# A change to a kernel

A Trainium2 kernel in raw Bass. Each change is traced through the code before it is run; then its result is given, and at the end why.

## The inputs

From the reference program:

~~~python
kernel_name = 'mk_conv_preact_d1_conv_nchw256_988218'
_drawn_inputs = setup_inputs
def setup_inputs(seed: int = 0):
    np.random.seed(seed)
    _w = jnp.asarray
    def _rec_inputs():
        import jax
        import jax.numpy as jnp
        _gk = jax.random.key(seed)
        x = -0.000125 + 0.9999 * jax.random.normal(jax.random.fold_in(_gk, 1), (8, 256, 128, 128), jnp.float32)
        return x
    x = _rec_inputs()
    def _L0_conv_setup():
        import jax, jax.numpy as jnp
        import numpy as np
        B, C, H, W = (8, 256, 128, 128)
        HEADS = 16
        HEADC = C // HEADS
        EPS = 1e-05
        def _layernorm(x, w, b):
            mean = jnp.mean(x, axis=-1, keepdims=True)
            std = jnp.std(x, axis=-1, keepdims=True, ddof=1)
            return (x - mean) / (std + EPS) * w + b
        key = jax.random.key(seed)
        k1, k2 = jax.random.split(key)
        x = jax.random.normal(k1, (B, C, H, W), dtype=jnp.float32)
        w_qkv = jax.random.normal(k2, (3 * C, C), dtype=jnp.float32) * (1.0 / np.sqrt(C))
        b_qkv = jnp.zeros((3 * C,), dtype=jnp.float32)
        kln_w = jnp.ones((HEADS, HEADC), dtype=jnp.float32)
        kln_b = jnp.zeros((HEADS, HEADC), dtype=jnp.float32)
        vln_w = jnp.ones((HEADS, HEADC), dtype=jnp.float32)
        vln_b = jnp.zeros((HEADS, HEADC), dtype=jnp.float32)
        return {'x': x, 'w_qkv': w_qkv, 'b_qkv': b_qkv, 'kln_w': kln_w, 'kln_b': kln_b, 'vln_w': vln_w, 'vln_b': vln_b}
    _L0_conv_all = _L0_conv_setup()
    _L0_conv_in = {k: v for k, v in _L0_conv_all.items() if k in ('w_qkv', 'b_qkv', 'kln_w', 'kln_b', 'vln_w', 'vln_b', )}
    del _L0_conv_all
    return {
        "x": x,
        "L0_conv_w_qkv": _L0_conv_in["w_qkv"],
        "L0_conv_b_qkv": _L0_conv_in["b_qkv"],
        "L0_conv_kln_w": _L0_conv_in["kln_w"],
        "L0_conv_kln_b": _L0_conv_in["kln_b"],
        "L0_conv_vln_w": _L0_conv_in["vln_w"],
        "L0_conv_vln_b": _L0_conv_in["vln_b"],
    }
def setup_inputs(seed=0):
    import zlib
    import numpy as np
    out = dict(_drawn_inputs(seed))
    spreads = {'L0_conv_b_qkv': (0.0, 0.1),
     'L0_conv_kln_w': (1.0, 0.2),
     'L0_conv_kln_b': (0.0, 0.1),
     'L0_conv_vln_w': (1.0, 0.2),
     'L0_conv_vln_b': (0.0, 0.1)}
    factors = {}
    for name, (base, spread) in spreads.items():
        noise = np.random.default_rng([zlib.crc32(name.encode()), seed]).standard_normal(out[name].shape)
        drawn = base * np.exp(spread * noise) if base else spread * noise
        out[name] = jnp.asarray(drawn.astype(out[name].dtype))
    for name, factor in factors.items():
        out[name] = (out[name] * factor).astype(out[name].dtype)
    return out
~~~

## The kernel

This version passes the check below. Parts that the changes do not touch are left out, as marked.

~~~python
from contextlib import ExitStack
import concourse.bass as bass
from concourse import mybir
B, C, H, W = 8, 256, 128, 128
N = H * W
HEADS, D = 16, 16
J = D - 1
P = 128
HALVES = C // P
NG = 32
GROUP = C // NG
PAIR = 2 * 3 * D
PAIRS = HEADS // 2
GN_EPS, LN_EPS = 1e-5, 1e-5
KV = 2 * HEADS * J
TILE = 128
GT = 2
STEP = TILE * GT
UNIT = 2 * STEP
SLOT = 2 * UNIT
ISTEPS = N // STEP
IUNITS = N // UNIT
STEPS = B * ISTEPS
PACK = 32
LAG = 5
SHIFT = ISTEPS + LAG
ACC = 3
RING = 72
FREE = 8
KVS = 3
XAS = 3
XSS = 3
OUTS = 3
STATS_OVER = 53
AGGR = STATS_OVER
MEAN = AGGR + 3
FOLD = 10
Y_SCALE = 64.0
W_SCALE = 1024.0
M_SCALE = 2048.0
TINY = 1e-30
C_MASK, C_AVG, C_KEPT = 0, 128, 256
C_HEL, C_QG, C_EG, C_QL, C_EL = 256, 316, 348, 380, 508
C_WIDTH = 636
fp32 = mybir.dt.float32
fp16 = mybir.dt.float16
ALU = mybir.AluOpType
ACT = mybir.ActivationFunctionType
AX = mybir.AxisListType
RMAX = bass.bass_isa.ReduceOp.max
def build(nc, x, w_qkv, b_qkv, kln_w, kln_b, vln_w, vln_b, consts, out):
# ... lines 52 to 54 left out
    with ctx:
        def sb(name, shape, dt):
            return ctx.enter_context(nc.sbuf_tensor(name, shape, dt))
        def sem(name):
            return ctx.enter_context(nc.semaphore(name))
# ... lines 60 to 63 left out
        kv = sb("kv", [P, KVS, GT, 2 * HEADS, D], fp32)
# ... lines 65 to 68 left out
        w_hi = sb("w_hi", [P, HALVES, KV], fp16)
        w_lo = sb("w_lo", [P, HALVES, KV], fp16)
        bias = sb("bias", [P, KV], fp32)
# ... lines 72 to 74 left out
        g_mat = sb("g_mat", [P, 2, C + 1], fp32)
        l_mat = sb("l_mat", [P, 2, P], fp32)
# ... lines 77 to 86 left out
        gn_eps = sb("gn_eps", [P, 1], fp32)
        gl_max = sb("gl_max", [P, 4], fp32)
        gl_scale = sb("gl_scale", [P, 4], fp32)
        gl_inv = sb("gl_inv", [P, 4], fp32)
        row_scale = sb("row_scale", [P, 2], fp32)
        gmean = sb("gmean", [P, 2, HALVES], fp32)
        x_scale = sb("x_scale", [P, 2, HALVES], fp32)
        y_scale = sb("y_scale", [P, 2, HALVES], fp32)
# ... lines 95 to 101 left out
        words = ring[:, :, :, :, :].rearrange("p s l a t -> p (s l a t)").bitcast(fp32)
        room = words[:, 0:FREE * 2 * STEP]
        at = [0]
        def setup_room(rows, width):
            at[0] += width
            assert at[0] <= FREE * 2 * STEP
            return room[0:rows, at[0] - width:at[0]]
        tab2 = setup_room(P, C_WIDTH - C_KEPT)
        wt = setup_room(PAIR, PAIRS * (C + 1)).rearrange("p (t n) -> p t n", t=PAIRS)
        ones = setup_room(1, P)
        brow = setup_room(1, KV)
        klw = setup_room(PAIR, PAIRS)
        klb = setup_room(PAIR, PAIRS)
        lk = setup_room(PAIR, PAIRS * 32).rearrange("p (t n) -> p t n", t=PAIRS)
        vlw = setup_room(P, C)
        vlb = setup_room(P, C)
        wmax = setup_room(P, 3 * 32).rearrange("p (a n) -> p a n", a=3)
        amax = setup_room(P, 32)
        alpha = setup_room(P, 32)
        w0 = C_WIDTH - C_KEPT
        ws = room[:, w0:w0 + KV]
        prod = ctx.enter_context(nc.psum_tensor("prod", [P, 4, 512], fp32))
        blend = ctx.enter_context(nc.psum_tensor("blend", [P, 2, 512], fp32))
        acc = ctx.enter_context(nc.psum_tensor("acc", [P, 512], fp32))
        small = ctx.enter_context(nc.psum_tensor("small", [P, 512], fp32))
        hel = tab2[0:PAIR, C_HEL - C_KEPT:C_HEL - C_KEPT + 60].rearrange("p (v x) -> p v x", v=2)
        avg = tab[:, C_AVG:C_AVG + P]
        mask = tab[:, C_MASK:C_MASK + P]
        consts_in = sem("consts_in")
        setup_cleared = sem("setup_cleared")
        setup_ident = sem("setup_ident")
        setup_w = sem("setup_w")
        setup_g = sem("setup_g")
        setup_lk = sem("setup_lk")
        setup_amax = sem("setup_amax")
        setup_wmax = sem("setup_wmax")
        setup_brow = sem("setup_brow")
        setup_rows = sem("setup_rows")
        setup_scale = sem("setup_scale")
        setup_done = sem("setup_done")
        act_setup = sem("act_setup")
        first_in = [sem(f"first_in{i}") for i in range(N // SLOT)]
        xa_in = [sem(f"xa_in{i}") for i in range(XAS)]
        xs_in = [sem(f"xs_in{i}") for i in range(XSS)]
        stored = [sem(f"stored{i}") for i in range(OUTS)]
        stats_done = sem("stats_done")
        chan_ready = sem("chan_ready")
        group_sum = sem("group_sum")
        std_ready = sem("std_ready")
        scale_ready = sem("scale_ready")
        normed = sem("normed")
        hi_ready = sem("hi_ready")
        split_ready = sem("split_ready")
# ... lines 155 to 176 left out
        dve_step = sem("dve_step")
        block = ctx.enter_context(nc.Block())
        def first_slot(i):
            at = (FREE + 4 * i) * 2 * STEP
            return words[:, at:at + HALVES * SLOT].rearrange("p (a t) -> p a t", a=HALVES)
        def unit_x(v):
            if v < IUNITS:
                return first_slot(v // 2)[:, :, (v % 2) * UNIT:(v % 2 + 1) * UNIT]
            return xa[:, v % XAS, :, :]
        def step_x(s):
            return unit_x(s // 2)[:, :, (s % 2) * STEP:(s % 2 + 1) * STEP]
        def y_hi(s):
            return ring[:, s % RING, 0, :, :]
        def y_lo(s):
            return ring[:, s % RING, 1, :, :]
        def loads_of(v):
            return v // XAS - (IUNITS + (v - IUNITS) % XAS) // XAS + 1
        def chunks(j):
            n = 2 * IUNITS
            return range(n * min(j, STATS_OVER) // STATS_OVER, n * min(j + 1, STATS_OVER) // STATS_OVER)
        @block.sync
        def _(sp):
            for i in range(N // SLOT):
                sp.dma_start(first_slot(i), x_v[0, :, :, i * SLOT:(i + 1) * SLOT]).then_inc(first_in[i], 16)
            def load_unit(v):
                if v - XAS >= IUNITS:
                    sp.wait_ge(split_ready, 2 * (v - XAS) + 2)
                b, u = v // IUNITS, v % IUNITS
                sp.dma_start(xa[:, v % XAS, :, :], x_v[b, :, :, u * UNIT:(u + 1) * UNIT])\
                  .then_inc(xa_in[v % XAS], 16)
            def load_chunk(b, c):
                n = (b - 1) * 2 * IUNITS + c
                if n >= XSS:
                    sp.wait_ge(stats_done, 2 * IUNITS + n - XSS + 1)
                sp.dma_start(xs[:, n % XSS, :], x_v[b, :, c % 2, c // 2 * UNIT:(c // 2 + 1) * UNIT])\
                  .then_inc(xs_in[n % XSS], 16)
            def store(k):
                b, u, half = k // ISTEPS, k % ISTEPS // 2, k % 2
                sp.wait_ge(evacuated, k + 1)
                sp.dma_start(out_v[b, :, half, u * UNIT:(u + 1) * UNIT], o_sb[:, k % OUTS, :])\
                  .then_inc(stored[k % OUTS], 16)
            sp.wait_ge(setup_done, 1)
            for c in range(XSS):
                load_chunk(1, c)
            for s in range(STEPS + SHIFT):
                v = (s + 6) // 2
                if s % 2 == 0 and IUNITS <= v < B * IUNITS:
                    load_unit(v)
                b, j = (s + 2) // ISTEPS, (s + 2) % ISTEPS
                if b + 1 < B:
                    for c in chunks(j):
                        if b > 0 or c >= XSS:
                            load_chunk(b + 1, c)
                if s >= SHIFT:
                    store(s - SHIFT)
            for i in range(OUTS):
                sp.wait_ge(stored[i], 16 * len(range(i, STEPS, OUTS)))
        @block.gpsimd
        def _(pool):
            nc.gpsimd.memset(klw, 0.0)
            nc.gpsimd.memset(klb, 0.0).then_inc(setup_cleared, 1)
            nc.gpsimd.memset(ident[:, :], 1.0).then_inc(setup_cleared, 1)
            pool.wait_ge(setup_cleared, 2)
            nc.gpsimd.affine_select(ident[:, :], ident[:, :], [[-1, P]], ALU.is_equal, 0.0, base=0,
                                    channel_multiplier=1).then_inc(setup_ident, 1)
            pool.wait_ge(setup_wmax, 1)
            nc.gpsimd.partition_all_reduce(amax, wmax[:, 0, :], P, RMAX).then_inc(setup_amax, 1)
            def low(s):
                pool.wait_ge(hi_ready, s + 1)
                nc.gpsimd.tensor_tensor(y_lo(s), step_x(s), y_hi(s), ALU.subtract).then_inc(split_ready, 1)
            def sigmas(s):
                pool.wait_ge(sigma_ready, s + 1)
                i = s % KVS
                nc.gpsimd.tensor_tensor(kv[:, i, :, :, J], sigma[:, i, :, :],
                                        eps_h[:, None, :].to_broadcast([P, GT, 2 * HEADS]),
                                        ALU.add).then_inc(pool_sig, 1)
                pool.wait_ge(pool_sig, s + 1)
                nc.gpsimd.tensor_tensor(sig_kv[:, i, :, :], kv[:, i, :, 0:HEADS, J],
                                        kv[:, i, :, HEADS:, J], ALU.mult).then_inc(sig_kv_ready, 1)
            def scale_v(s):
                pool.wait_ge(inv_ready, s + 1)
                i = s % KVS
                v = kv[:, i, :, HEADS:, :]
                nc.gpsimd.tensor_tensor(v, v, inv_kv[:, i, :, :, None].to_broadcast([P, GT, HEADS, D]),
                                        ALU.mult).then_inc(v_scaled, 1)
            low(0)
            low(1)
            for w in range(STEPS + 1):
                if w >= 1:
                    sigmas(w - 1)
                if w + 2 < STEPS:
                    low(w + 2)
                if w >= 1:
                    scale_v(w - 1)
        @block.scalar
        def _(act):
            act.dma_start(tab[:, :], consts[:, 0:C_KEPT]).then_inc(consts_in, 16)
            act.dma_start(tab2, consts[:, C_KEPT:]).then_inc(consts_in, 16)
            with nc.allow_non_contiguous_dma(reason="small parameters"):
                act.dma_start(wt[:, :, 0:C], w_qkv.rearrange("(t p) c -> p t c", p=PAIR)).then_inc(consts_in, 16)
                act.dma_start(wt[:, :, C:C + 1], b_qkv.rearrange("(t p one) -> p t one", p=PAIR, one=1)).then_inc(consts_in, 16)
                act.dma_start(vlw, vln_w.rearrange("(one h) d -> one (h d)", one=1).to_broadcast([P, C])).then_inc(consts_in, 16)
                act.dma_start(vlb, vln_b.rearrange("(one h) d -> one (h d)", one=1).to_broadcast([P, C])).then_inc(consts_in, 16)
                act.wait_ge(setup_cleared, 1)
                for row in range(2):
                    q0 = row * 3 * D
                    act.dma_start(klw[q0:q0 + D, :], kln_w.rearrange("(t r) d -> r d t", r=2)[row]).then_inc(consts_in, 16)
                    act.dma_start(klb[q0:q0 + D, :], kln_b.rearrange("(t r) d -> r d t", r=2)[row]).then_inc(consts_in, 16)
            act.wait_ge(setup_g, 1)
            nc.scalar.activation(g_mat[:, 0, :], blend[:, 0, 0:C + 1], ACT.Copy).then_inc(act_setup, 1)
            nc.scalar.activation(g_mat[:, 1, :], blend[:, 1, 0:C + 1], ACT.Copy).then_inc(act_setup, 1)
            def group_std(b):
                act.wait_ge(group_sum, 2 * b + 2)
                nc.scalar.activation(x_scale[:, b % 2, :], small[:, 0:HALVES], ACT.Sqrt,
                                     scale=1.0 / Y_SCALE ** 2, bias=gn_eps[:, 0:1]).then_inc(std_ready, 1)
            def normalise(v, a):
                b = v // IUNITS
                if v % IUNITS == 0 and a == 0:
                    act.wait_ge(scale_ready, b + 1)
                if v >= IUNITS:
                    act.wait_ge(xa_in[v % XAS], 16 * loads_of(v))
                t = unit_x(v)[:, a, :]
                nc.scalar.activation(t, t, ACT.Identity, scale=y_scale[:, b % 2, a:a + 1],
                                     bias=y_shift[:, b % 2, a:a + 1]).then_inc(normed, 1)
            def high(s):
                act.wait_ge(normed, 2 * (s // 2) + 2)
                if FREE <= s < RING:
                    act.wait_ge(split_ready, s - FREE + 4)
                if s >= RING:
                    act.wait_ge(mixed, (s - RING) // 2 * 2 + 2)
                nc.scalar.activation(y_hi(s), step_x(s), ACT.Copy).then_inc(hi_ready, 1)
            def squares(s):
                act.wait_ge(biased, s + 1)
                if s >= 1:
                    act.wait_ge(summed, s)
                nc.scalar.activation(sq[:, :].rearrange("p (t h j) -> p t h j", t=GT, j=J),
                                     kv[:, s % KVS, :, :, 0:J], ACT.Square).then_inc(squared, 1)
            def roots(s):
                act.wait_ge(summed, s + 1)
                t = sigma[:, s % KVS, :, :]
                nc.scalar.activation(t, t, ACT.Sqrt, scale=1.0 / (D - 1)).then_inc(sigma_ready, 1)
            def evacuate(k):
                b, half = k // ISTEPS, k % 2
                if k % ISTEPS == 0:
                    act.wait_ge(shift_ready, b + 1)
                if k >= OUTS:
                    act.wait_ge(stored[k % OUTS], 16 * (k // OUTS))
                act.wait_ge(mixed, k + 1)
                nc.scalar.activation(o_sb[:, k % OUTS, :], blend[:, half, :], ACT.Identity,
                                     scale=out_scale[:, b % 2, half:half + 1],
                                     bias=shift[:, b % 2, half:half + 1]).then_inc(evacuated, 1)
            def copy_u(b):
                act.wait_ge(u_prod, b + 1)
                nc.scalar.activation(u_mat[:, :, 0:C], small[:, :].rearrange("p (g c) -> p g c", g=2),
                                     ACT.Copy).then_inc(u_ready, 1)
                nc.scalar.activation(u_mat[:, :, C:C + 1], acc[:, 2 * P:2 * P + 2].rearrange("p (g c) -> p g c", g=2),
                                     ACT.Copy).then_inc(u_ready, 1)
            group_std(0)
            normalise(0, 0)
            normalise(0, 1)
            high(0)
            high(1)
            normalise(1, 0)
            normalise(1, 1)
            high(2)
            normalise(2, 0)
            for w in range(STEPS + SHIFT - 1):
                b, j = w // ISTEPS, w % ISTEPS
                v, a = ((w + 5) // 2, 0) if w % 2 else ((w + 4) // 2, 1)
                if v < B * IUNITS:
                    normalise(v, a)
                if w < STEPS:
                    squares(w)
# ... lines 350 to 360 left out
        def _(dve):
            count = [0]
            def own(ins):
                count[0] += 1
                ins.then_inc(dve_step, 1)
                dve.wait_ge(dve_step, count[0])
            def first_stats(slots):
                for i in slots:
                    dve.wait_ge(first_in[i], 16)
                    for half in range(HALVES):
                        for h in range(SLOT // UNIT):
                            dve.bn_stats(stats[:, half, 2 * i + h, :],
                                         first_slot(i)[:, half, h * UNIT:(h + 1) * UNIT]).then_inc(stats_done, 1)
            dve.memset(ones, 1.0)
            dve.memset(acc[:, :], 0.0)
            dve.wait_ge(consts_in, 16 * 10)
            qg = tab2[0:PAIR, C_QG - C_KEPT:C_QG - C_KEPT + 32]
            eg = tab2[0:PAIR, C_EG - C_KEPT:C_EG - C_KEPT + 32]
            for t in range(PAIRS):
                own(dve.tensor_scalar(lk[:, t, :], qg, klw[:, t:t + 1], None, ALU.mult))
            for t in range(PAIRS):
                ins = dve.scalar_tensor_tensor(lk[:, t, :], eg, klb[:, t:t + 1], lk[:, t, :], ALU.mult, ALU.add)
            ins.then_inc(setup_lk, 1)
            for g in range(2):
                w_g, b_g = vlw[:, g * P:(g + 1) * P], vlb[:, g * P:(g + 1) * P]
                own(dve.tensor_tensor(l_mat[:, g, :], tab2[:, C_QL - C_KEPT:C_QL - C_KEPT + P], w_g, ALU.mult))
                own(dve.tensor_tensor(b_g, tab2[:, C_EL - C_KEPT:C_EL - C_KEPT + P], b_g, ALU.mult))
                own(dve.tensor_tensor(l_mat[:, g, :], l_mat[:, g, :], b_g, ALU.add))
            first_stats(range(0, 3))
            dve.wait_ge(setup_w, 1)
            dve.tensor_copy(brow, prod[0:1, 2, 0:KV]).then_inc(setup_brow, 1)
            first_stats(range(3, 4))
            dve.wait_ge(setup_w, 2)
            for i, bank in enumerate((0, 1, 3)):
                own(dve.tensor_reduce(wmax[:, i, :], prod[:, bank, 0:KV].rearrange("p (h j) -> p h j", j=J),
                                      AX.X, ALU.max, apply_absolute_value=True))
            own(dve.tensor_tensor(wmax[:, 0, :], wmax[:, 0, :], wmax[:, 1, :], ALU.max))
            dve.tensor_tensor(wmax[:, 0, :], wmax[:, 0, :], wmax[:, 2, :], ALU.max).then_inc(setup_wmax, 1)
            dve.wait_ge(act_setup, 2)
            own(dve.tensor_reduce(gl_max[:, 0:2], g_mat[:, :, 0:C], AX.X, ALU.max, apply_absolute_value=True))
            dve.tensor_reduce(gl_max[:, 2:4], l_mat[:, :, :], AX.X, ALU.max, apply_absolute_value=True).then_inc(setup_rows, 1)
            first_stats(range(4, 6))
            dve.wait_ge(setup_scale, 1)
            own(dve.tensor_scalar(gl_scale[:, :], small[:, 0:4], float(N), TINY, ALU.mult, ALU.max))
            own(dve.reciprocal(gl_inv[:, :], gl_scale[:, :]))
            for g in range(2):
                own(dve.tensor_scalar(g_mat[:, g, :], g_mat[:, g, :], gl_inv[:, g:g + 1], None, ALU.mult))
                own(dve.tensor_scalar(l_mat[:, g, :], l_mat[:, g, :], gl_inv[:, 2 + g:3 + g], None, ALU.mult))
            own(dve.tensor_tensor(row_scale[:, :], gl_scale[:, 0:2], gl_scale[:, 2:4], ALU.mult))
            dve.wait_ge(setup_amax, 1)
            own(dve.tensor_scalar(amax, amax, TINY, None, ALU.max))
            own(dve.reciprocal(alpha, amax))
            own(dve.tensor_scalar(eps_h[:, :], alpha, LN_EPS * W_SCALE * Y_SCALE, None, ALU.mult))
            own(dve.tensor_scalar(alpha, alpha, W_SCALE, None, ALU.mult))
            heads = alpha[:, :, None].to_broadcast([P, 2 * HEADS, J])
            for a in range(HALVES):
                own(dve.tensor_tensor(ws.rearrange("p (h j) -> p h j", j=J),
                                      prod[:, a, 0:KV].rearrange("p (h j) -> p h j", j=J), heads, ALU.mult))
                own(dve.tensor_copy(w_hi[:, a, :], ws))
                own(dve.tensor_tensor(w_lo[:, a, :], ws, w_hi[:, a, :], ALU.subtract))
            own(dve.tensor_tensor(ws.rearrange("p (h j) -> p h j", j=J),
                                  prod[:, 3, 0:KV].rearrange("p (h j) -> p h j", j=J), heads, ALU.mult))
            own(dve.tensor_scalar(bias[:, :], ws, Y_SCALE, None, ALU.mult))
            dve.memset(gn_eps[:, :], GN_EPS / Y_SCALE ** 2).then_inc(setup_done, 1)
            def chunk_stats(b, c):
                n = (b - 1) * 2 * IUNITS + c
                dve.wait_ge(xs_in[n % XSS], 16 * (n // XSS + 1))
                dve.bn_stats(stats[:, c % 2, c // 2, :], xs[:, n % XSS, :]).then_inc(stats_done, 1)
            def channel_stats(b, a):
                if a == 0:
                    dve.wait_ge(stats_done, 2 * IUNITS * (b + 1))
                ins = dve.bn_aggr(chan[:, a, :], stats[:, a, :, :])
                if a == HALVES - 1:
                    ins.then_inc(chan_ready, 1)
            def group_mean(b):
                dve.wait_ge(group_sum, 2 * b + 1)
                own(dve.tensor_copy(gmean[:, b % 2, :], small[:, 0:HALVES]))
                own(dve.tensor_tensor(dev[:, :], chan[:, :, 0], gmean[:, b % 2, :], ALU.subtract))
                own(dve.tensor_tensor(dev2[:, :], dev[:, :], dev[:, :], ALU.mult))
                dve.tensor_tensor(dev[:, :], dev2[:, :], chan[:, :, 1], ALU.add).then_inc(chan_ready, 1)
            def group_scale(b):
                i = b % 2
                dve.wait_ge(std_ready, b + 1)
                own(dve.reciprocal(y_scale[:, i, :], x_scale[:, i, :]))
                dve.scalar_tensor_tensor(y_shift[:, i, :], gmean[:, i, :], -1.0, y_scale[:, i, :],
                                         ALU.mult, ALU.mult).then_inc(scale_ready, 1)
            def fold_rows(b):
                i = b % 2
# ... lines 449 to 458 left out
                dve.tensor_scalar(s_mat[:, 0, :], ident[:, :], f_row[:, 0:1], None, ALU.mult)
                dve.tensor_scalar(s_mat[:, 1, :], ident[:, :], f_row[:, 1:2], None, ALU.mult).then_inc(fold_ready, 1)
            def fold(b):
                dve.wait_ge(fold_prod, b + 1)
                dve.tensor_tensor(l_sc[:, :, :], l_mat[:, :, :],
                                  small[:, 0:2 * P].rearrange("p (g c) -> p g c", g=2), ALU.mult)
                dve.tensor_scalar(d_mat[:, 0, :], ident[:, :], d_row[:, 0:1], None, ALU.mult)
                dve.tensor_scalar(d_mat[:, 1, :], ident[:, :], d_row[:, 1:2], None, ALU.mult).then_inc(folded, 1)
            def add_bias(s):
                if s >= KVS:
                    dve.wait_ge(kv_done, s - KVS + 1)
                dve.wait_ge(projected, s + 1)
                dve.tensor_tensor(
                    kv[:, s % KVS, :, :, 0:J],
                    prod[:, 2 * (s % 2):2 * (s % 2) + 2, 0:KV].rearrange("p t (h j) -> p t h j", j=J),
                    bias[:, :].rearrange("p (h j) -> p h j", j=J)[:, None, :, :].to_broadcast([P, GT, 2 * HEADS, J]),
                    ALU.add).then_inc(biased, 1)
            def sum_squares(s):
                dve.wait_ge(squared, s + 1)
                dve.tensor_reduce(sigma[:, s % KVS, :, :],
                                  sq[:, :].rearrange("p (t h j) -> p t h j", t=GT, j=J),
                                  AX.X, ALU.add).then_inc(summed, 1)
            def invert(s):
                dve.wait_ge(sig_kv_ready, s + 1)
                dve.reciprocal(inv_kv[:, s % KVS, :, :], sig_kv[:, s % KVS, :, :]).then_inc(inv_ready, 1)
            def read_sums(b):
                dve.wait_ge(kv_done, ISTEPS * (b + 1))
                dve.tensor_tensor(s_mat[:, :, :], acc[:, 0:2 * P].rearrange("p (g c) -> p g c", g=2),
                                  mask[:, None, :].to_broadcast([P, 2, P]), ALU.mult).then_inc(s_ready, 1)
            def split_m(b):
                dve.wait_ge(m_prod, b + 1)
                hi = m_hi[:, b % 2, :, :, :].rearrange("p g a c -> p (g a c)")
                lo = m_lo[:, b % 2, :, :, :].rearrange("p g a c -> p (g a c)")
                own(dve.tensor_scalar(hi, small[:, :], M_SCALE, None, ALU.mult))
                dve.scalar_tensor_tensor(lo, small[:, :], M_SCALE, hi, ALU.mult, ALU.subtract).then_inc(m_ready, 1)
            def out_shift(b):
                i = b % 2
                dve.wait_ge(shift_prod, b + 1)
                own(dve.tensor_tensor(shift[:, i, :], small[:, 0:HALVES], total[:, i, :], ALU.mult))
                dve.tensor_tensor(shift[:, i, :], shift[:, i, :], gmean[:, i, :], ALU.add).then_inc(shift_ready, 1)
            first_stats(range(6, N // SLOT))
            for a in range(HALVES):
                channel_stats(0, a)
            group_mean(0)
            group_scale(0)
            for w in range(STEPS + 4):
                b, j = w // ISTEPS, w % ISTEPS
                if w < STEPS:
                    add_bias(w)
                if 1 <= w <= STEPS:
                    invert(w - 1)
                if j == 1 and b >= 1:
# ... lines 511 to 531 left out
        def _(pe):
            pe.wait_ge(consts_in, 16 * 10)
            pe.wait_ge(setup_lk, 1)
            for t in range(PAIRS):
                for a in range(HALVES):
                    o = prod[:, a, 0:KV].rearrange("p (v x) -> p v x", v=2)[:, :, 30 * t:30 * t + 30]
                    pe.matmul(o, wt[:, t, a * P:(a + 1) * P], hel, start=True, stop=True)
                o = prod[0:1, 2, 0:KV].rearrange("p (v x) -> p v x", v=2)[:, :, 30 * t:30 * t + 30]
                ins = pe.matmul(o, wt[:, t, C:C + 1], hel, start=True, stop=True)
            ins.then_inc(setup_w, 1)
            for t in range(PAIRS):
                r = 32 * (t % 4)
                ins = pe.matmul(blend[r:r + 32, t // 4, 0:C + 1], lk[:, t, :], wt[:, t, :], start=True, stop=True)
            ins.then_inc(setup_g, 1)
            pe.wait_ge(setup_brow, 1)
            pe.matmul(prod[:, 3, 0:KV], ones, brow, start=True, stop=True).then_inc(setup_w, 1)
            pe.wait_ge(setup_rows, 1)
            pe.matmul(small[:, 0:4], mask, gl_max[:, :], start=True, stop=True).then_inc(setup_scale, 1)
            pe.wait_ge(setup_ident, 1)
            pe.wait_ge(setup_done, 1)
            def mean_over_group(b):
                pe.wait_ge(chan_ready, 2 * b + 1)
                pe.matmul(small[:, 0:HALVES], avg, chan[:, :, 0], start=True, stop=True).then_inc(group_sum, 1)
            def square_over_group(b):
                pe.wait_ge(chan_ready, 2 * b + 2)
                pe.matmul(small[:, 0:HALVES], avg, dev[:, :], start=True, stop=True).then_inc(group_sum, 1)
            def project(s, t):
                if t == 0:
                    pe.wait_ge(split_ready, s + 1)
                    if s >= 2:
                        pe.wait_ge(biased, s - 1)
                o = prod[:, 2 * (s % 2) + t, 0:KV]
                tok = slice(t * TILE, (t + 1) * TILE)
                for a in range(HALVES):
                    hi, lo = y_hi(s)[:, a, tok], y_lo(s)[:, a, tok]
                    pe.matmul(o, hi, w_hi[:, a, :], start=a == 0, stop=False)
                    pe.matmul(o, hi, w_lo[:, a, :], start=False, stop=False)
                    ins = pe.matmul(o, lo, w_hi[:, a, :], start=False, stop=a == HALVES - 1)
                if t == GT - 1:
                    ins.then_inc(projected, 1)
            def accumulate(s):
                pe.wait_ge(v_scaled, s + 1)
# ... lines 574 to 577 left out
                for t in range(GT):
                    for g in range(2):
                        for r in range(0, P, PACK):
                            h = 8 * g + r // D
                            ins = pe.matmul(acc[r:r + PACK, g * P + r:g * P + r + PACK],
# ... lines 583 to 586 left out
                                            skip_group_check=True)
                ins.then_inc(kv_done, 1)
            def mix(k):
                b, u, half = k // ISTEPS, k // 2, k % 2
# ... lines 591 to 595 left out
                for a in range(HALVES):
# ... lines 597 to 599 left out
                    ins = pe.matmul(blend[:, half, :], m_lo[:, b % 2, half, a, :], hi, start=False,
                                    stop=a == HALVES - 1)
                ins.then_inc(mixed, 1)
            def spread_rows(b):
                pe.wait_ge(fold_ready, b + 1)
                for g in range(2):
                    ins = pe.matmul(small[:, g * P:(g + 1) * P], mask, s_mat[:, g, :], start=True, stop=True)
                ins.then_inc(fold_prod, 1)
            def multiply_u(b):
                pe.wait_ge(s_ready, b + 1)
                for g in range(2):
                    pe.matmul(small[:, g * C:(g + 1) * C], s_mat[:, g, :], g_mat[:, g, 0:C], start=True, stop=True)
                for g in range(2):
                    ins = pe.matmul(acc[:, 2 * P + g:2 * P + g + 1], s_mat[:, g, :], g_mat[:, g, C:C + 1],
                                    start=True, stop=True, skip_group_check=True)
                ins.then_inc(u_prod, 1)
            def multiply_m(b):
                pe.wait_ge(u_ready, 2 * (b + 1))
                pe.wait_ge(folded, b + 1)
                for g in range(2):
                    for a in range(HALVES):
                        o = small[:, g * C + a * P:g * C + (a + 1) * P]
                        ins = pe.matmul(o, u_mat[:, g, a * P:(a + 1) * P], l_sc[:, g, :], start=True, stop=a != g)
                        if a == g:
                            ins = pe.matmul(o, ident[:, :], d_mat[:, g, :], start=False, stop=True)
                ins.then_inc(m_prod, 1)
            def multiply_shift(b):
                pe.wait_ge(m_ready, b + 1)
                for g in range(2):
                    ins = pe.matmul(small[:, g:g + 1], l_sc[:, g, :], u_mat[:, g, C:C + 1], start=True, stop=True)
                ins.then_inc(shift_prod, 1)
            mean_over_group(0)
            square_over_group(0)
            for s in range(STEPS + SHIFT):
                b, j = s // ISTEPS, s % ISTEPS
                if s >= SHIFT:
                    mix(s - SHIFT)
                if b + 1 < B and j == MEAN:
                    mean_over_group(b + 1)
                if b + 1 < B and j == MEAN + 1:
# ... lines 640 to 675 left out
_INS = ["x", "L0_conv_w_qkv", "L0_conv_b_qkv", "L0_conv_kln_w", "L0_conv_kln_b", "L0_conv_vln_w", "L0_conv_vln_b"]
def kernel(**inputs):
# ... lines 678 to 683 left out
    for name in _INS:
        a = _np.ascontiguousarray(inputs[name])
        arrays[f"in_{name}"] = a
        args.append(nc.dram_tensor(f"in_{name}", a.shape, _mybir.dt.from_np(a.dtype), kind="ExternalInput").ap())
    tables = _tables()
    arrays["in_tables"] = tables
    args.append(nc.dram_tensor("in_tables", tables.shape, fp32, kind="ExternalInput").ap())
    args.append(nc.dram_tensor("out_0", (B, C, H, W), fp32, kind="ExternalOutput").ap())
# ... lines 692 to 695 left out
~~~

## The check

Each version is built for the chip and then run in the instruction-level simulator with its race detector on. The run must end, and the outputs must be finite and agree with the reference within bounds. A version can fail by a data race, a semaphore race, a deadlock, NaN or inf, wrong values, a read of memory that it has not written, or a refusal by the build. The simulator fills memory that was never written with NaN and refuses most reads of bytes that still belong to an earlier tile. The race detector takes semaphore waits and drains, with what follows from them, as order. Queue order serves between TensorE's matmuls and transposes, except in the row-tile case below; on another engine it does not order a compute instruction's write after an earlier compute instruction's read, whatever the distance. It also counts as data races, when nothing orders them, two engines on one PSUM bank and 32-partition quadrant, reads included; two matmuls from different row tiles of one tiling mode into one bank and quadrant; and two Pool instructions in which different Q7 cores both read or both write the same 16 partitions, the cores being counted from each operand's start partition. A wait on an engine's compute instruction covers its earlier compute instructions. Most reads of SBUF or PSUM bytes last written under another tensor's name are refused, padding included.

## Change 1, to the kernel above

~~~diff
--- before.py
+++ after.py
@@ -119,7 +119,10 @@
         amax = setup_room(P, 32)
         alpha = setup_room(P, 32)
         w0 = C_WIDTH - C_KEPT
-        ws = room[:, w0:w0 + KV]
+        ws = room[:, w0:w0 + 3 * KV].rearrange("p (i n) -> p i n", i=3)
+        lk2 = kv[0:PAIR, 0, :, :, :].rearrange("p a h j -> p (a h j)")[:, 0:PAIRS * 32]\
+            .rearrange("p (t n) -> p t n", t=PAIRS)
+        l_mat2 = kv[:, 1, :, :, :].rearrange("p a h j -> p (a h j)")[:, 0:2 * P].rearrange("p (g c) -> p g c", g=2)
         prod = ctx.enter_context(nc.psum_tensor("prod", [P, 4, 512], fp32))
         blend = ctx.enter_context(nc.psum_tensor("blend", [P, 2, 512], fp32))
         acc = ctx.enter_context(nc.psum_tensor("acc", [P, 512], fp32))
@@ -130,6 +133,17 @@
         consts_in = sem("consts_in")
         setup_cleared = sem("setup_cleared")
         setup_ident = sem("setup_ident")
+        setup_lkw = sem("setup_lkw")
+        setup_lkb = sem("setup_lkb")
+        setup_lw = sem("setup_lw")
+        setup_lb = sem("setup_lb")
+        setup_l = sem("setup_l")
+        setup_copied = sem("setup_copied")
+        setup_alpha = sem("setup_alpha")
+        setup_ws = sem("setup_ws")
+        setup_hi = sem("setup_hi")
+        setup_lo = sem("setup_lo")
+        setup_inv = sem("setup_inv")
         setup_w = sem("setup_w")
         setup_g = sem("setup_g")
         setup_lk = sem("setup_lk")
@@ -138,7 +152,6 @@
         setup_brow = sem("setup_brow")
         setup_rows = sem("setup_rows")
         setup_scale = sem("setup_scale")
-        setup_done = sem("setup_done")
         act_setup = sem("act_setup")
         first_in = [sem(f"first_in{i}") for i in range(N // SLOT)]
         xa_in = [sem(f"xa_in{i}") for i in range(XAS)]
@@ -197,6 +210,8 @@
         @block.sync
         def _(sp):
             for i in range(N // SLOT):
+                if i == 1:
+                    sp.wait_ge(consts_in, 16 * 10)
                 sp.dma_start(first_slot(i), x_v[0, :, :, i * SLOT:(i + 1) * SLOT]).then_inc(first_in[i], 16)
             def load_unit(v):
                 if v - XAS >= IUNITS:
@@ -215,7 +230,6 @@
                 sp.wait_ge(evacuated, k + 1)
                 sp.dma_start(out_v[b, :, half, u * UNIT:(u + 1) * UNIT], o_sb[:, k % OUTS, :])\
                   .then_inc(stored[k % OUTS], 16)
-            sp.wait_ge(setup_done, 1)
             for c in range(XSS):
                 load_chunk(1, c)
             for s in range(STEPS + SHIFT):
@@ -233,14 +247,45 @@
                 sp.wait_ge(stored[i], 16 * len(range(i, STEPS, OUTS)))
         @block.gpsimd
         def _(pool):
+            nc.gpsimd.memset(ones, 1.0)
             nc.gpsimd.memset(klw, 0.0)
             nc.gpsimd.memset(klb, 0.0).then_inc(setup_cleared, 1)
             nc.gpsimd.memset(ident[:, :], 1.0).then_inc(setup_cleared, 1)
             pool.wait_ge(setup_cleared, 2)
             nc.gpsimd.affine_select(ident[:, :], ident[:, :], [[-1, P]], ALU.is_equal, 0.0, base=0,
                                     channel_multiplier=1).then_inc(setup_ident, 1)
+            pool.wait_ge(consts_in, 16 * 10)
+            qg = tab2[0:PAIR, C_QG - C_KEPT:C_QG - C_KEPT + 32]
+            eg = tab2[0:PAIR, C_EG - C_KEPT:C_EG - C_KEPT + 32]
+            wide = [PAIR, PAIRS, 32]
+            nc.gpsimd.tensor_tensor(lk, qg[:, None, :].to_broadcast(wide), klw[:, :, None].to_broadcast(wide),
+                                    ALU.mult).then_inc(setup_lkw, 1)
+            nc.gpsimd.tensor_tensor(lk2, eg[:, None, :].to_broadcast(wide), klb[:, :, None].to_broadcast(wide),
+                                    ALU.mult).then_inc(setup_lkb, 1)
+            pool.wait_ge(setup_lkw, 1)
+            pool.wait_ge(setup_lkb, 1)
+            nc.gpsimd.tensor_tensor(lk, lk, lk2, ALU.add).then_inc(setup_lk, 1)
+            ql = tab2[:, C_QL - C_KEPT:C_QL - C_KEPT + P]
+            el = tab2[:, C_EL - C_KEPT:C_EL - C_KEPT + P]
+            wide = [P, 2, P]
+            nc.gpsimd.tensor_tensor(l_mat[:, :, :], ql[:, None, :].to_broadcast(wide),
+                                    vlw.rearrange("p (g c) -> p g c", g=2), ALU.mult).then_inc(setup_lw, 1)
+            nc.gpsimd.tensor_tensor(l_mat2, el[:, None, :].to_broadcast(wide),
+                                    vlb.rearrange("p (g c) -> p g c", g=2), ALU.mult).then_inc(setup_lb, 1)
+            pool.wait_ge(setup_lw, 1)
+            pool.wait_ge(setup_lb, 1)
+            nc.gpsimd.tensor_tensor(l_mat[:, :, :], l_mat[:, :, :], l_mat2, ALU.add).then_inc(setup_l, 1)
             pool.wait_ge(setup_wmax, 1)
             nc.gpsimd.partition_all_reduce(amax, wmax[:, 0, :], P, RMAX).then_inc(setup_amax, 1)
+            pool.wait_ge(setup_alpha, 1)
+            pool.wait_ge(setup_copied, 3)
+            for i in range(3):
+                w = ws[:, i, :].rearrange("p (h j) -> p h j", j=J)
+                nc.gpsimd.tensor_tensor(w, w, alpha[:, :, None].to_broadcast([P, 2 * HEADS, J]),
+                                        ALU.mult).then_inc(setup_ws, 1)
+            for a in range(HALVES):
+                pool.wait_ge(setup_hi, a + 1)
+                nc.gpsimd.tensor_tensor(w_lo[:, a, :], ws[:, a, :], w_hi[:, a, :], ALU.subtract).then_inc(setup_lo, 1)
             def low(s):
                 pool.wait_ge(hi_ready, s + 1)
                 nc.gpsimd.tensor_tensor(y_lo(s), step_x(s), y_hi(s), ALU.subtract).then_inc(split_ready, 1)
@@ -282,9 +327,19 @@
                     q0 = row * 3 * D
                     act.dma_start(klw[q0:q0 + D, :], kln_w.rearrange("(t r) d -> r d t", r=2)[row]).then_inc(consts_in, 16)
                     act.dma_start(klb[q0:q0 + D, :], kln_b.rearrange("(t r) d -> r d t", r=2)[row]).then_inc(consts_in, 16)
+            act.wait_ge(setup_w, 1)
+            nc.scalar.activation(brow, prod[0:1, 2, 0:KV], ACT.Copy).then_inc(setup_brow, 1)
             act.wait_ge(setup_g, 1)
             nc.scalar.activation(g_mat[:, 0, :], blend[:, 0, 0:C + 1], ACT.Copy).then_inc(act_setup, 1)
             nc.scalar.activation(g_mat[:, 1, :], blend[:, 1, 0:C + 1], ACT.Copy).then_inc(act_setup, 1)
+            nc.scalar.activation(ws[:, 0, :], prod[:, 0, 0:KV], ACT.Copy).then_inc(setup_copied, 1)
+            nc.scalar.activation(ws[:, 1, :], prod[:, 1, 0:KV], ACT.Copy).then_inc(setup_copied, 1)
+            act.wait_ge(setup_w, 2)
+            nc.scalar.activation(ws[:, 2, :], prod[:, 3, 0:KV], ACT.Copy).then_inc(setup_copied, 1)
+            act.wait_ge(setup_ws, 3)
+            for a in range(HALVES):
+                nc.scalar.activation(w_hi[:, a, :], ws[:, a, :], ACT.Copy).then_inc(setup_hi, 1)
+            nc.scalar.activation(bias[:, :], ws[:, 2, :], ACT.Copy, scale=Y_SCALE).then_inc(setup_hi, 1)
             def group_std(b):
                 act.wait_ge(group_sum, 2 * b + 2)
                 nc.scalar.activation(x_scale[:, b % 2, :], small[:, 0:HALVES], ACT.Sqrt,
@@ -333,7 +388,6 @@
                                      ACT.Copy).then_inc(u_ready, 1)
             group_std(0)
             normalise(0, 0)
-            normalise(0, 1)
             high(0)
             high(1)
             normalise(1, 0)
@@ -371,25 +425,9 @@
                         for h in range(SLOT // UNIT):
                             dve.bn_stats(stats[:, half, 2 * i + h, :],
                                          first_slot(i)[:, half, h * UNIT:(h + 1) * UNIT]).then_inc(stats_done, 1)
-            dve.memset(ones, 1.0)
             dve.memset(acc[:, :], 0.0)
-            dve.wait_ge(consts_in, 16 * 10)
-            qg = tab2[0:PAIR, C_QG - C_KEPT:C_QG - C_KEPT + 32]
-            eg = tab2[0:PAIR, C_EG - C_KEPT:C_EG - C_KEPT + 32]
-            for t in range(PAIRS):
-                own(dve.tensor_scalar(lk[:, t, :], qg, klw[:, t:t + 1], None, ALU.mult))
-            for t in range(PAIRS):
-                ins = dve.scalar_tensor_tensor(lk[:, t, :], eg, klb[:, t:t + 1], lk[:, t, :], ALU.mult, ALU.add)
-            ins.then_inc(setup_lk, 1)
-            for g in range(2):
-                w_g, b_g = vlw[:, g * P:(g + 1) * P], vlb[:, g * P:(g + 1) * P]
-                own(dve.tensor_tensor(l_mat[:, g, :], tab2[:, C_QL - C_KEPT:C_QL - C_KEPT + P], w_g, ALU.mult))
-                own(dve.tensor_tensor(b_g, tab2[:, C_EL - C_KEPT:C_EL - C_KEPT + P], b_g, ALU.mult))
-                own(dve.tensor_tensor(l_mat[:, g, :], l_mat[:, g, :], b_g, ALU.add))
-            first_stats(range(0, 3))
-            dve.wait_ge(setup_w, 1)
-            dve.tensor_copy(brow, prod[0:1, 2, 0:KV]).then_inc(setup_brow, 1)
-            first_stats(range(3, 4))
+            dve.memset(gn_eps[:, :], GN_EPS / Y_SCALE ** 2)
+            first_stats(range(0, 9))
             dve.wait_ge(setup_w, 2)
             for i, bank in enumerate((0, 1, 3)):
                 own(dve.tensor_reduce(wmax[:, i, :], prod[:, bank, 0:KV].rearrange("p (h j) -> p h j", j=J),
@@ -397,31 +435,21 @@
             own(dve.tensor_tensor(wmax[:, 0, :], wmax[:, 0, :], wmax[:, 1, :], ALU.max))
             dve.tensor_tensor(wmax[:, 0, :], wmax[:, 0, :], wmax[:, 2, :], ALU.max).then_inc(setup_wmax, 1)
             dve.wait_ge(act_setup, 2)
+            dve.wait_ge(setup_l, 1)
             own(dve.tensor_reduce(gl_max[:, 0:2], g_mat[:, :, 0:C], AX.X, ALU.max, apply_absolute_value=True))
             dve.tensor_reduce(gl_max[:, 2:4], l_mat[:, :, :], AX.X, ALU.max, apply_absolute_value=True).then_inc(setup_rows, 1)
-            first_stats(range(4, 6))
-            dve.wait_ge(setup_scale, 1)
-            own(dve.tensor_scalar(gl_scale[:, :], small[:, 0:4], float(N), TINY, ALU.mult, ALU.max))
-            own(dve.reciprocal(gl_inv[:, :], gl_scale[:, :]))
-            for g in range(2):
-                own(dve.tensor_scalar(g_mat[:, g, :], g_mat[:, g, :], gl_inv[:, g:g + 1], None, ALU.mult))
-                own(dve.tensor_scalar(l_mat[:, g, :], l_mat[:, g, :], gl_inv[:, 2 + g:3 + g], None, ALU.mult))
-            own(dve.tensor_tensor(row_scale[:, :], gl_scale[:, 0:2], gl_scale[:, 2:4], ALU.mult))
             dve.wait_ge(setup_amax, 1)
             own(dve.tensor_scalar(amax, amax, TINY, None, ALU.max))
             own(dve.reciprocal(alpha, amax))
             own(dve.tensor_scalar(eps_h[:, :], alpha, LN_EPS * W_SCALE * Y_SCALE, None, ALU.mult))
-            own(dve.tensor_scalar(alpha, alpha, W_SCALE, None, ALU.mult))
-            heads = alpha[:, :, None].to_broadcast([P, 2 * HEADS, J])
-            for a in range(HALVES):
-                own(dve.tensor_tensor(ws.rearrange("p (h j) -> p h j", j=J),
-                                      prod[:, a, 0:KV].rearrange("p (h j) -> p h j", j=J), heads, ALU.mult))
-                own(dve.tensor_copy(w_hi[:, a, :], ws))
-                own(dve.tensor_tensor(w_lo[:, a, :], ws, w_hi[:, a, :], ALU.subtract))
-            own(dve.tensor_tensor(ws.rearrange("p (h j) -> p h j", j=J),
-                                  prod[:, 3, 0:KV].rearrange("p (h j) -> p h j", j=J), heads, ALU.mult))
-            own(dve.tensor_scalar(bias[:, :], ws, Y_SCALE, None, ALU.mult))
-            dve.memset(gn_eps[:, :], GN_EPS / Y_SCALE ** 2).then_inc(setup_done, 1)
+            dve.tensor_scalar(alpha, alpha, W_SCALE, None, ALU.mult).then_inc(setup_alpha, 1)
+            dve.wait_ge(setup_scale, 1)
+            own(dve.tensor_scalar(gl_scale[:, :], small[:, 0:4], float(N), TINY, ALU.mult, ALU.max))
+            own(dve.reciprocal(gl_inv[:, :], gl_scale[:, :]))
+            own(dve.tensor_tensor(row_scale[:, :], gl_scale[:, 0:2], gl_scale[:, 2:4], ALU.mult))
+            for g in range(2):
+                dve.tensor_scalar(g_mat[:, g, :], g_mat[:, g, :], gl_inv[:, g:g + 1], None, ALU.mult)
+                dve.tensor_scalar(l_mat[:, g, :], l_mat[:, g, :], gl_inv[:, 2 + g:3 + g], None, ALU.mult)
             def chunk_stats(b, c):
                 n = (b - 1) * 2 * IUNITS + c
                 dve.wait_ge(xs_in[n % XSS], 16 * (n // XSS + 1))
@@ -496,11 +524,15 @@
                 dve.wait_ge(shift_prod, b + 1)
                 own(dve.tensor_tensor(shift[:, i, :], small[:, 0:HALVES], total[:, i, :], ALU.mult))
                 dve.tensor_tensor(shift[:, i, :], shift[:, i, :], gmean[:, i, :], ALU.add).then_inc(shift_ready, 1)
-            first_stats(range(6, N // SLOT))
+            first_stats(range(9, N // SLOT))
             for a in range(HALVES):
                 channel_stats(0, a)
             group_mean(0)
             group_scale(0)
+            dve.wait_ge(scale_ready, 1)
+            first_half = unit_x(0)[:, 1, :]
+            dve.tensor_scalar(first_half, first_half, gmean[:, 0, 1:2], y_scale[:, 0, 1:2],
+                              ALU.subtract, ALU.mult).then_inc(normed, 1)
             for w in range(STEPS + 4):
                 b, j = w // ISTEPS, w % ISTEPS
                 if w < STEPS:
@@ -548,7 +580,8 @@
             pe.wait_ge(setup_rows, 1)
             pe.matmul(small[:, 0:4], mask, gl_max[:, :], start=True, stop=True).then_inc(setup_scale, 1)
             pe.wait_ge(setup_ident, 1)
-            pe.wait_ge(setup_done, 1)
+            pe.wait_ge(setup_hi, 3)
+            pe.wait_ge(setup_lo, 2)
             def mean_over_group(b):
                 pe.wait_ge(chan_ready, 2 * b + 1)
                 pe.matmul(small[:, 0:HALVES], avg, chan[:, :, 0], start=True, stop=True).then_inc(group_sum, 1)
@@ -628,8 +661,14 @@
                 for g in range(2):
                     ins = pe.matmul(small[:, g:g + 1], l_sc[:, g, :], u_mat[:, g, C:C + 1], start=True, stop=True)
                 ins.then_inc(shift_prod, 1)
+            def unread(count):
+                for _ in range(count):
+                    pe.matmul(blend[:, 0, 0:KV], w_hi[:, 0, 0:P], w_hi[:, 1, :], start=True, stop=True)
+            pe.wait_ge(stats_done, 48)
+            unread(24)
             mean_over_group(0)
             square_over_group(0)
+            unread(16)
             for s in range(STEPS + SHIFT):
                 b, j = s // ISTEPS, s % ISTEPS
                 if s >= SHIFT:
~~~

### Trace

1. The diff, hunk by hunk.
   - `ws` grows to three 480-wide planes over `room`. `lk2` and `l_mat2` are new views of `kv` slots 0 and 1.
   - Eleven semaphores are added and `setup_done` goes.
   - SP waits for `consts_in` before slot 1 and loses its `setup_done` wait.
   - Pool gains the `ones` memset, the `lk` and `l_mat` products, the `alpha` scaling of `ws` and the writes of `w_lo`.
   - ACT gains the `brow` copy, three copies out of `prod` into `ws`, `w_hi` and `bias`, and loses `normalise(0, 1)`.
   - DVE loses that setup work, regroups `first_stats`, reorders the scaling and takes over half 1 of unit 0.
   - PE waits `setup_hi` 3 and `setup_lo` 2, and gains `unread` matmuls into `blend` bank 0.

2. Does the wider `ws` overlap live data? The room offsets are: `tab2` 0–380, `wt` 380–2436 (8 × 257), `ones` to 2564, `brow` to 3044, `klw`/`klb` to 3060, `lk` to 3316, `vlw`/`vlb` to 3828, `wmax` to 3924, `amax` to 3956, `alpha` to 3988. `ws` is 380–1820, wholly inside `wt`. The last `wt` readers are the eight matmuls ending in `setup_g`, and ACT writes `ws` after `act.wait_ge(setup_g, 1)`. That wait closes it.

3. Are `lk2` and `l_mat2` safe in `kv`? A slot holds 2 × 32 × 16 = 1024 fp32 and each view takes 256. Pool writes them and then reads them behind `setup_lkb` and `setup_lb`. DVE first writes slot 0 in `add_bias(0)` after `projected`, and PE waited `setup_lk` first. For slot 1, DVE itself waited `setup_l`. No clash.

4. Are the Pool products right and legal? `lk` = qg·klw[t] + eg·klb[t], and `l_mat` = QL·vlw + EL·vlb, as before. Shapes are [96, 8, 32] and [128, 2, 128]. Every operand is in SBUF and starts at partition 0, so each core keeps its own 16 partitions. Pool waits for 160 on `consts_in`, and ACT issues exactly ten loads: two tables, two for `wt`, `vlw`, `vlb` and four rows. `ones` precedes `setup_lk` on Pool, and PE waits for that.

5. Can the SP wait deadlock? ACT's loads need only `setup_cleared` from Pool's memsets, which depend on nothing. Slot 0 is issued earlier. DVE's `first_stats(range(0, 9))` therefore proceeds, giving 36 on `stats_done`. No cycle.

6. Who touches `prod` during setup? PE writes banks 0, 1 and 2, then increments `setup_w` to 1. ACT reads bank 2 for `brow`, and PE then writes bank 3 (`setup_w` 2) after `setup_brow`. PE against ACT is ordered.

7. What about ACT against DVE on `prod`? ACT, after `setup_g`, does
   `nc.scalar.activation(ws[:, 0, :], prod[:, 0, 0:KV], ACT.Copy)`, then bank 1, then after `act.wait_ge(setup_w, 2)` bank 3.
   DVE, after `dve.wait_ge(setup_w, 2)`, does
   `for i, bank in enumerate((0, 1, 3)): own(dve.tensor_reduce(wmax[:, i, :], prod[:, bank, 0:KV]...`.
   Both read all four quadrants of banks 0, 1 and 3. Does some wait order them? DVE's waits before the reduces are `first_in[0..8]`, its own step counts and `setup_w` 2. The `setup_w` 2 chain goes back through PE to `setup_brow`, which is ACT's `brow` copy, earlier than the three copies in question. DVE's `act_setup` wait follows the reduces, and even `act_setup` 2 covers only the `g_mat` copies, issued before the `prod` copies. Nothing on DVE waits for `setup_copied`; only Pool does.

8. The other direction: before its copies ACT waits for `setup_cleared` 1, from Pool's memsets, and for `setup_w` 1, `setup_g` and `setup_w` 2, all from PE. PE's waits up to there are `consts_in`, `setup_lk` (Pool) and `setup_brow` (ACT). None descends from a DVE reduce. `setup_ws` 3, which does descend from `wmax` through `setup_amax` and `setup_alpha`, is waited for only after the copies. So no order exists either way on banks 0, 1 and 3.

9. Do two reads matter? The Trainium skill's page on PSUM says that ScalarE and VectorE accesses to one bank and quadrant at once raise a collision, reads with reads included. The check counts the same pair. The nine slots of statistics may separate the accesses in time, but that is timing and not a wait. Before the change DVE alone read these banks for both `wmax` and the scaled weights. This is a finding.

10. The rest of the setup chain: Pool scales `ws` after `setup_alpha` and `setup_copied` 3; ACT reads it after `setup_ws` 3; `w_lo` waits for `setup_hi` a+1. PE waits for both before real work. DVE computes `amax`, `alpha` and `eps_h` with `own` between dependent steps. `gl_scale` reads `small` after `setup_scale`. The unguarded `g_mat`/`l_mat` scalings are read much later, behind `s_ready` and `fold_prod`, and their earlier readers end before `setup_rows`, which PE waits for ahead of `setup_scale`.

11. With `setup_done` gone, can `y_hi` overwrite `ws` too soon? `high(1)` writes words 512–767, inside `ws`. It waits for `normed` 2, hence DVE's half, hence `group_sum` from PE, which waited for `setup_lo` 2. Closed by `pe.wait_ge(setup_lo, 2)`.

12. Does the moved half share `normed` badly? `high(0)` waits for 2. ACT has issued only `normalise(0, 0)` (one increment), and DVE gives the other; ACT's next increment comes after `high(1)`. So 2 needs both. Value: (x − gmean)·y_scale equals x·y_scale + y_shift. DVE's in-place write follows its `bn_stats` reads through its wait for `stats_done` 64, and `scale_ready` 1 covers `y_scale`.

13. `unread` writes `blend` bank 0 after `setup_hi` 3, and ACT's `g_mat` copies precede that increment. Its operands `w_hi` are fp16 and written. `stats_done` 48 is reached in slots 9–11, after DVE's setup, which needs only earlier PE work. It closes without a hang.

14. Weighing: values, liveness and reuse of the room hold up. The one fault is ACT and DVE reading `prod` banks 0, 1 and 3 with no semaphore path between them; it exists on every schedule as a missing order and lies in setup, before any output. The forecast is a data race reported as a PSUM bank conflict.

Verdict before the run: it fails with a data race (chance of passing: 10 in 100).

### Result

The version failed with a data race.

~~~text
PsumBankConflict: PSUM bank conflict (core 0): DVE READ(prod) and the earlier Activation READ(prod) both use PSUM bank 0, partitions 0-31, and nothing orders them: the earlier instruction is Activation instruction #14 and engine DVE is only synchronized with Activation instructions through #11.
Prior Instruction I-6578 : ACT Activation out=[dt.float32@ring_set+380:[[36864, 128], [1, 480]]] in=[dt.float32@prod_set:[[2048, 128], [1, 480]], 0, 1, 0] func=ActivationFunctionType.Copy  update:S[setup_copied]++1
Current Instruction I-13271 : DVE TensorReduce wait:S[setup_w]>=2 out=[dt.float32@ring_set+3828:[[36864, 128], [1, 32]]] in=[dt.float32@prod_set:[[2048, 128], [15, 32], [1, 15]]] op=AluOpType.max axis=AxisListType.X apply_absolute_value=True  update:S[dve_step]++1
~~~

## Trying a fix

Step 7 found this fault. Activation #14 is the copy of `prod` bank 0 into `ws`; DVE's `tensor_reduce` behind `setup_w` 2 knows Activation only through #11, the `brow` copy. One DVE wait for `setup_copied` 3 orders banks 0, 1 and 3.

~~~diff
--- before.py
+++ after.py
@@ -430,4 +430,5 @@
             first_stats(range(0, 9))
             dve.wait_ge(setup_w, 2)
+            dve.wait_ge(setup_copied, 3)
             for i, bank in enumerate((0, 1, 3)):
                 own(dve.tensor_reduce(wmax[:, i, :], prod[:, bank, 0:KV].rearrange("p (h j) -> p h j", j=J),
~~~

All three ACT copies now precede all three DVE reduces, so no pair on `prod` stays open. The copies wait for `setup_cleared`, `setup_w` and `setup_g`, whose chains run through PE, Pool, ACT's `brow` copy and the loads, never through a DVE reduce, so no cycle forms. `setup_copied` gets exactly three increments. Later writes by `project` follow `setup_hi` 3, which descends from the reduces. The remaining risk is a second fault hidden by this one, perhaps beside left-out lines. Chance of passing: 86 in 100.

The patched version passed the check.

The pass confirms, in the simulator, that the wait orders the three copies before the reduces and that no second fault shows; the patched version was not run on a chip. The patch cures the fault and keeps the change. It gives up overlap: the bank 0 reduce now waits for all three copies. Waits for `setup_copied` 1, 2 and 3 inside the reduce loop would be another place to mend, which no run tested.

## Why change 1 failed

The rule is in the message and the check, and on the Trainium skill's PSUM page: two engines on one bank and quadrant conflict even when both only read. In the setup of the passing kernel DVE alone read those three banks, for the maxima and for the scaling.

On a chip, overlapping reads raise `PSUM_COLLISION` and mostly return wrong data. Whether the nine slots of statistics keep them apart in time there is not run.

The trace in hindsight. The forecast was right, and by the real cause. Steps 7, 8 and 9 decided it, and they hold.

Step 13 is false in "which needs only earlier PE work": DVE's setup also waits `setup_l` and `setup_amax` from Pool and `act_setup` from ACT. All of them come before the `unread` matmuls, so its conclusion that nothing hangs stands.

The offsets that steps 2 and 11 use are supported by the printed `ring_set+380` for `ws` and `ring_set+3828` for `wmax`. The pass of the patched version settles, for the simulator, the remaining new accesses in steps 3 to 6 and 10 to 13.

To carry over. When a change moves one engine's copy out of PSUM to another engine while the first still reads the same banks, look for a wait, on either engine, that orders each pair of accesses to a shared bank and quadrant, and trace which instruction of the other engine it really covers, reads against reads included.
